# A change to a kernel

A Trainium2 kernel in raw Bass. Each change is traced through the code before it is run; then its result is given, and at the end why.

## The inputs

The reference program's inputs, by name, type and shape:

~~~text
x: float32 [64, 32, 512]
ctx_512: float32 [64, 257, 256]
L0_xattn_Wq: float32 [512, 512]
L0_xattn_Wkv: float32 [1024, 256]
L0_xattn_Wo: float32 [512, 512]
L0_attn_wq: float32 [512, 512]
L0_attn_w_down: float32 [512, 256]
L0_attn_wk_up: float32 [256, 512]
L0_attn_wv_up: float32 [256, 512]
L0_attn_wo: float32 [512, 512]
L0_ffn_Wr: float32 [512, 8]
L0_ffn_W1: float32 [8, 512, 768]
L0_ffn_W2: float32 [8, 768, 512]
L0_ffn_W3: float32 [8, 512, 768]
~~~

## The kernel

This version passes the check below. Parts that the changes do not touch are left out, as marked.

~~~python
from contextlib import ExitStack
import numpy as np
import concourse.bass as bass
from concourse import mybir
from concourse.alu_op_type import AluOpType as ALU
F32 = mybir.dt.float32
F32R = mybir.dt.float32r
I32 = mybir.dt.int32
U32 = mybir.dt.uint32
ACT = mybir.ActivationFunctionType
AX_X = mybir.AxisListType.X
P = 128
# ... lines 13 to 15 left out
def need(eng, sem, value):
    if isinstance(value, int) and value <= 0:
        return
    eng.wait_ge(sem, value)
def peeled(eng, n, body):
    body(0, True, n == 1)
    if n > 2:
        with eng.Fori(1, n - 1) as i:
# ... lines 24 to 37 left out
def block_constants(nc, ctx, no_token, n_tok, tiles):
    ident = ctx.enter_context(nc.sbuf_tensor("ident", [P, P], F32))
    quad_mask = ctx.enter_context(nc.sbuf_tensor("quad_mask", [LAST_ROWS, 4, 32], F32))
    s = ctx.enter_context(nc.semaphore("const_ready"))
    with nc.Block() as block:
        @block.gpsimd
        def _(pool):
            pool.memset(ident[:], 0.0).then_inc(s, 1)
            pool.memset(quad_mask[:], 0.0).then_inc(s, 1)
            pool.wait_ge(s, 2)
            pool.affine_select(out=ident[:], in_=ident[:], compare_op=ALU.not_equal, fill=1.0, base=0,
                               pattern=[[-1, P]], channel_multiplier=1).then_inc(s, 1)
            for n, row in enumerate((0, 4, 8, 12)):
# ... lines 51 to 55 left out
            tiles.constants(pool)
            pool.wait_ge(s, 9)
    return ident, quad_mask
def cross_attention(nc, x_in, ctx_in, Wq, Wkv, Wo, x_res, ident, quad_mask, vlast_dram, spare,
                    spare_x, ahead, beside):
    n_tile = x_res.shape[1]
    C = x_res.shape[2]
# ... lines 63 to 68 left out
    BT = P // HD
    CH = 2
    LAST = CH * P
    assert NK == LAST + 1
    assert LAST_ROWS == BT * NQ
    assert n_tile % 2 == 0 and n_tile >= 6
    KW = LAST + 2
    SCALE = HD ** -0.5
    with ExitStack() as ctx:
        def sb(name, shape, dt=F32):
            return ctx.enter_context(nc.sbuf_tensor(name, shape, dt))
        def sem(name):
            return ctx.enter_context(nc.semaphore(name))
# ... lines 82 to 100 left out
        def statistics(dve, i):
            dve.bn_stats(st6[:], x_res[:, i, :]).then_inc(v_ln, 1)
# ... lines 103 to 107 left out
        def normalise(dve, i):
            need(dve, pe_X, i)
            dve.wait_ge(g_ln, i + 1)
            dve.tensor_scalar(xn, x_res[:, i, :], mv[:, 0:1], rstd[:], ALU.subtract, ALU.mult
# ... lines 112 to 121 left out
        with ExitStack() as setup:
            def sbs(name, shape, dt=F32):
                return setup.enter_context(nc.sbuf_tensor(name, shape, dt))
# ... lines 125 to 134 left out
            zeroed = setup.enter_context(nc.semaphore("w_zeroed"))
# ... lines 136 to 149 left out
            with nc.Block() as block:
                @block.sync
                def _(sp):
                    sp.dma_start(raw_zl[:], ctx_in[:, LAST, :]).then_inc(loaded[3], 16)
                    xt = x_in.rearrange("(i p) c -> p i c", p=P)
                    sp.dma_start(x_res[:, 0, :], xt[:, 0, :]).then_inc(x_first, 16)
# ... lines 156 to 159 left out
                    sp.dma_start(x_res[:, 1:, :], xt[:, 1:, :]).then_inc(x_rest, 16)
# ... lines 161 to 164 left out
                def _(pool):
# ... lines 166 to 170 left out
                    pool.memset(VL[:], 0.0).then_inc(zeroed, 1)
                    pool.wait_ge(zeroed, 1)
                @block.tensor
                def _(pe):
                    for n, (load, blocks, _dst, width) in enumerate(jobs):
# ... lines 176 to 180 left out
                        for o, src in enumerate(blocks):
                            mm = pe.transpose(ring[n % 6][:, o * width:(o + 1) * width], src,
                                              ident[0:src.shape[0], 0:src.shape[0]])
# ... lines 184 to 189 left out
                def _(act):
                    for n, (_load, blocks, (hi, _lo), width) in enumerate(jobs):
# ... lines 192 to 196 left out
                def _(dve):
# ... lines 198 to 200 left out
                    for n, (_load, blocks, (hi, lo), width) in enumerate(jobs[:n_split]):
# ... lines 202 to 214 left out
        PL = sb("PL", [LAST_ROWS, NQ, BT, HD])
        OT_hi, OT_lo = sb("OT_hi", [P, NQ, P], F32R), sb("OT_lo", [P, NQ, P], F32R)
        carrier = sb("xa_carrier", [P, 1])
# ... lines 218 to 231 left out
        def by_pair(eng, tile):
# ... lines 233 to 235 left out
            peeled(eng, n_tile // 2, body)
# ... lines 237 to 240 left out
        with nc.Block() as block:
            @block.sync
            def _(sp):
# ... lines 244 to 264 left out
            def _(pe):
                def turn_z(s, j, i):
                    pe.wait_ge(z_got[j], 16 * i + 16)
                    for k in range(KL):
                        for c in range(CH):
                            at = (k * CH + c) * P
                            mm = pe.transpose(bank_z[:, at:at + P], z_in[j][:, c, k * P:(k + 1) * P], ident[:])
                    mm.then_inc(pe_T, 1)
                def turn_x(i):
                    pe.wait_ge(v_ln, LN * i + 4)
                    for k in range(KC):
                        mm = pe.transpose(bank_o[:, k * P:(k + 1) * P], xn[:, k * P:(k + 1) * P], ident[:])
# ... lines 277 to 292 left out
                def turn_p(s):
                    pe.wait_ge(v_N, s + 1)
                    for c in range(CH):
                        for m in range(NQ):
                            mm = pe.transpose(bank_pt[c][:, m * P:(m + 1) * P], Pr[:, m, c * P:(c + 1) * P], ident[:])
                        mm.then_inc(pe_PT, 1)
                def turn_last(i):
                    pe.transpose(bank_o[0:LAST_ROWS, 0:P], p_last[:].rearrange("p m j -> p (m j)"), ident[:]
# ... lines 301 to 401 left out
            def _(act):
                def z_hi(s):
                    act.wait_ge(pe_T, s + 1)
                    act.copy(zT_hi[:, :, 0:LAST], bank_z[:].rearrange("p (k q) -> p k q", k=KL)).then_inc(a_T, 1)
# ... lines 406 to 408 left out
                def q_out(i, slot, halves):
                    act.wait_ge(pe_Q, 2 * i + max(halves) + 1)
                    at = slice(halves[0] * C // 2, (halves[-1] + 1) * C // 2)
                    act.mul(Qp[slot][:, at], bank_o[:, at], SCALE).then_inc(a_Q, len(halves))
# ... lines 413 to 416 left out
                def qk_hi(s, slot, j, steps):
                    act.wait_ge(a_QK, steps)
# ... lines 419 to 434 left out
                z_hi(0)
# ... lines 436 to 441 left out
                def tile(i, u, first, last, more):
                    for j in range(BT):
# ... lines 444 to 448 left out
                            if m == 0:
                                need(act, pe_PT, 2 * s)
                                need(act, v_R, s)
                            act.activation(Pr[:, m, 0:NK], bank_s[:, m, 0:NK], ACT.Exp, bias=nmax[:, m:m + 1],
                                           scale=1.0, accum_out=rsum[:, m:m + 1]).then_inc(a_E, 1)
                        if j == 0 and some:
                            u_out(s - 1, BT - 1)
                        if not (last and j == BT - 1):
                            t = u if j < BT - 1 else 1 - u
                            qk_hi(s + 1, t, (j + 1) % BT, BT * i + (BT if j < BT - 1 else 2 * BT))
                        if j == 2 and more:
# ... lines 460 to 470 stand in the diff
                        if j >= 2 and more:
                            q_out(i + 2, u, (j - 2,))
                by_pair(act, tile)
                u_out(s_end - 1, BT - 1)
                ot_hi(n_tile - 1)
            @block.vector
            def _(dve):
                def z_lo(s):
                    dve.wait_ge(a_T, s + 1)
                    dve.tensor_tensor(zT_lo[:, :, 0:LAST], bank_z[:].rearrange("p (k q) -> p k q", k=KL),
                                      zT_hi[:, :, 0:LAST].bitcast(F32), ALU.subtract).then_inc(v_T, 1)
# ... lines 482 to 503 left out
                def add_residual(i):
                    dve.wait_ge(pe_OP, i + 1)
                    dve.tensor_tensor(x_res[:, i, :], bank_o[:], x_res[:, i, :], ALU.add).then_inc(v_OP, 1)
# ... lines 507 to 548 left out
            def _(pool):
# ... lines 550 to 554 left out
                def split_z(s, j, i):
                    pool.wait_ge(z_got[j], 16 * i + 16)
                    need(pool, pe_U, s)
                    pool.tensor_tensor(carrier[:], mhalf[:], mhalf[:], ALU.add)
# ... lines 559 to 573 left out
class Steps:
    def __init__(self, sem, names):
        self.sem, self.names, self.next = sem, names.split(), 0
    def done(self, op, name):
        assert self.names[self.next] == name, (name, self.names[self.next])
        self.next = (self.next + 1) % len(self.names)
        return op.then_inc(self.sem, 1)
    def wait(self, eng, i, name):
        need(eng, self.sem, len(self.names) * i + self.names.index(name) + 1)
def statistics(dve, steps, i, suffix, x, st6, mv, waiter):
    dve.memset(waiter[:], 0.0)
    steps.done(dve.bn_stats(st6[:], x), "stats" + suffix)
    steps.wait(dve, i, "stats" + suffix)
    dve.memset(waiter[:], 0.0)
    steps.done(dve.bn_aggr(mv[:], st6[:]), "aggr" + suffix)
    steps.wait(dve, i, "aggr" + suffix)
    steps.done(dve.tensor_scalar(mv[:, 1:2], mv[:, 1:2], EPS, None, ALU.add), "eps" + suffix)
def normalise(dve, steps, pool_steps, i, suffix, x, mv, rstd, out):
    pool_steps.wait(dve, i, "rstd" + suffix)
    steps.done(dve.tensor_scalar(out[:], x, mv[:, 0:1], rstd[:], ALU.subtract, ALU.mult), "xn" + suffix)
class SelfAttentionWeights:
    def __init__(self, nc, ctx, later, wq, w_down, wk_up, wv_up, wo, Wr, rope):
        def sb(name, shape):
            return ctx.enter_context(nc.sbuf_tensor(name, shape, F32))
# ... lines 598 to 601 left out
        self.q, self.o = (within(slot.w13[:].rearrange("p a k c -> p (a k c)"), w) for slot, w in zip(later, (wq, wo)))
        self.k, self.v = (within(slot.w2[:].rearrange("p b c -> p (b c)"), w) for slot, w in zip(later, (wk_up, wv_up)))
        self.down = rows("sa_down", w_down)
        self.router = rows("sa_wr", Wr)
        self.rope = sb("rope_t", [P, 2, rope.shape[1] // 2])
        self.got = ctx.enter_context(nc.semaphore("sa_w_got"))
        self.loads = [(dst, src.rearrange("(k p) c -> p k c", p=P)) for dst, src in (
            (self.q, wq), (self.down[:], w_down), (self.k, wk_up), (self.v, wv_up), (self.o, wo), (self.router[:], Wr))]
        self.loads.append((self.rope[:], rope.rearrange("p (a d) -> p a d", a=2)))
    def load(self, sp):
        for dst, src in self.loads:
# ... lines 613 to 619 stand in the diff
    L = w.down.shape[2]
    KC, KL, NQ, HD, BT = C // P, L // P, C // P, 32, P // Tlen
    NH = C // HD
    SCALE = HD ** -0.5
# ... lines 624 to 632 stand in the diff
        def steps(name, names):
            return Steps(ctx.enter_context(nc.semaphore(name)), names)
        Wdown, Wg, rope_t = w.down, w.router, w.rope
        Wq_hi, Wq_lo = sb("sa_wq_hi", [P, KC, C], F32R), sb("sa_wq_lo", [P, KC, C], F32R)
        Wk_hi, Wk_lo = sb("sa_wk_hi", [P, KL, C], F32R), sb("sa_wk_lo", [P, KL, C], F32R)
        Wv_hi, Wv_lo = sb("sa_wv_hi", [P, KL, C], F32R), sb("sa_wv_lo", [P, KL, C], F32R)
        Wo_hi, Wo_lo = sb("sa_wo_hi", [P, KC, C], F32R), sb("sa_wo_lo", [P, KC, C], F32R)
        split_weights = [(w.q, Wq_hi, Wq_lo), (w.k, Wk_hi, Wk_lo), (w.v, Wv_hi, Wv_lo), (w.o, Wo_hi, Wo_lo)]
        below = sb("below", [P, P])
        ones = sb("ones", [P, P])
        rank8 = sb("rank8", [P, E])
# ... lines 644 to 648 left out
        qraw, kraw = sb("qraw", [P, C]), sb("kraw", [P, C])
        part_cos, part_sin = sb("part_cos", [P, C]), sb("part_sin", [P, C])
        qr, kr = sb("qr", [P, C]), sb("kr", [P, C])
# ... lines 652 to 659 left out
        waiter, carrier = sb("sa_waiter", [P, 1]), sb("sa_carrier", [P, n_tile])
        most = max(n for _, n in groups)
# ... lines 662 to 664 left out
        both = [sb(f"both{g}", [P, n + 1, E]) for g, (_at, n) in enumerate(groups)]
        prior = [sb(f"prior{g}", [P, n + 1, E]) for g, (_at, n) in enumerate(groups)]
# ... lines 667 to 670 left out
        share = val[:, :, :, 1].bitcast(F32)
# ... lines 672 to 676 left out
        n_early = groups[1][0] + groups[1][1]
        sent_early = ctx.enter_context(nc.semaphore("early_tokens_sent"))
        stored = ctx.enter_context(nc.semaphore("rows_stored"))
        kept = ctx.enter_context(nc.semaphore("residual_stored"))
        summed = ctx.enter_context(nc.semaphore("prior_summed"))
        pX, pQ, pL, pK, pV = (steps(n, "done") for n in ("pX", "pQ", "pL", "pK", "pV"))
        pS, pPV, pO, pX2, pG, pR = (steps(n, "done") for n in ("pS", "pPV", "pO", "pX2", "pG", "pR"))
        aX, aH, aQ, aL, aK, aV = (steps(n, "done") for n in ("aX", "aH", "aQ", "aL", "aK", "aV"))
        aE, aO, aX2, aW = (steps(n, "done") for n in ("aE", "aO", "aX2", "aW"))
        vN, vN2 = steps("vN", "stats aggr eps xn"), steps("vN2", "stats aggr eps xn")
        vH, vL, vT = steps("vH", "lo"), steps("vL", "lat"), steps("vT", "qt kt")
        vB = steps("vB", "mx sub sum rec prob pt")
# ... lines 689 to 695 stand in the diff
            return t[:].rearrange("p k c -> p (k c)")
        def chunks(b, n=C):
            return b[:, 0:n].rearrange("p (k q) -> p k q", q=P)
        with nc.Block() as block:
            @block.sync
            def _(sp):
                n_tok = n_tile * P
                xs_t = xs_dram[0:n_tok, :].rearrange("(i p) c -> i p c", p=P)
                out_t = out_dram.rearrange("(i p) c -> i p c", p=P)
                for i in range(n_tile):
                    vA.wait(sp, i, "add")
                    sp.dma_start(out_t[i], x_res[:, i, :]).then_inc(kept, 16)
                    if i == 0:
                        sp.dma_start(xs_dram[n_tok:n_tok + 1, :], x_res[0:1, 0, :]).then_inc(kept, 16)
                    vN2.wait(sp, i, "xn")
                    sp.dma_start(xs_t[i], xn2[:]).then_inc(stored, 16)
                    if i == n_early + 2:
                        sp.wait_ge(w_hi, 4)
                        sp.wait_ge(w_lo, 4)
                        first_tile.load_weights(sp)
                    if i == n_tile - 3:
                        sp.wait_ge(stored, 16 * (i + 1))
                        sp.wait_ge(sent_early, 32 * n_early)
                        first_tile.load_places(sp)
# ... lines 720 to 722 left out
            def _(pe):
                def turn(t):
                    vN.wait(pe, t, "xn")
                    aX.wait(pe, t - 1, "done")
                    for k in range(KC):
                        mm = pe.transpose(b_turn[:, k * P:(k + 1) * P], xn[:, k * P:(k + 1) * P], ident[:])
# ... lines 729 to 747 left out
                def up(bank, hi, lo, t, steps):
# ... lines 749 to 751 left out
                    steps.done(mm, "done")
# ... lines 753 to 760 left out
                def scores(i):
# ... lines 762 to 767 left out
                    pS.done(mm, "done")
                def turn_again(i):
# ... lines 770 to 774 left out
                    for k in range(KC):
                        mm = pe.transpose(b_v[:, k * P:(k + 1) * P], xn2[:, k * P:(k + 1) * P], ident[:])
                    pX2.done(mm, "done")
                def weighted(i):
                    vB.wait(pe, i, "pt")
# ... lines 780 to 795 left out
                def ranks(g):
                    at, n = groups[g]
                    vR.wait(pe, g, "both")
                    last = at + n + LEAD + 1
                    if has(last):
                        aV.wait(pe, last, "done")
                    aX2.wait(pe, min(at + n, n_tile - 2) if g < len(groups) - 1 else n_tile - 1, "done")
# ... lines 803 to 854 left out
                ranks(len(groups) - 2)
                turn_again(n_tile - 1)
                gate(n_tile - 1)
                ranks(len(groups) - 1)
            @block.scalar
            def _(act):
                def weights_hi(n):
                    raw, hi, _lo = split_weights[n]
                    act.copy(flat(hi), flat(raw)).then_inc(w_hi, 1)
                def turned(t):
                    pX.wait(act, t, "done")
                    pL.wait(act, t - 1, "done")
                    vH.wait(act, t - 1, "lo")
                    aX.done(act.copy(xnT[:], chunks(b_turn)), "done")
                def high(t):
                    aX.wait(act, t, "done")
                    pQ.wait(act, t - 1, "done")
                    aH.done(act.copy(xT_hi[:], xnT[:]), "done")
                def queries(t):
                    pQ.wait(act, t, "done")
                    gA.wait(act, t - 1, "q2")
                    aQ.done(act.copy(qraw[:], b_qo[:]), "done")
                def latents(t):
                    pL.wait(act, t, "done")
                    pV.wait(act, t - 1, "done")
                    aL.done(act.copy(latT_hi[:], chunks(b_lat, L)), "done")
                def keys(t):
                    pK.wait(act, t, "done")
                    gA.wait(act, t - 1, "k2")
                    aK.done(act.copy(kraw[:], b_lat[:]), "done")
                def values(t):
                    pV.wait(act, t, "done")
                    pPV.wait(act, t - LEAD, "done")
                    aV.done(act.copy(Vt[:, t % LEAD, :], b_v[:]), "done")
                def turned_again(i):
                    pX2.wait(act, i, "done")
                    pG.wait(act, i - 1, "done")
                    aX2.done(act.copy(xn2T[:], chunks(b_v)), "done")
                def gate(g):
                    n = groups[g][1]
                    vR.wait(act, g, "dl")
                    vR.wait(act, g - 1, "w1")
# ... lines 897 to 916 left out
                for i in range(n_tile):
                    vB.wait(act, i, "sub")
# ... lines 919 to 938 left out
                gate(len(groups) - 2)
                turned_again(n_tile - 1)
                gate(len(groups) - 1)
            @block.vector
            def _(dve):
# ... lines 944 to 947 left out
                def statistics(steps, t, st, m):
                    steps.done(dve.bn_stats(st[:], x_res[:, t, :]), "stats")
                    steps.wait(dve, t, "stats")
                    dve.memset(waiter[:], 0.0)
                    steps.done(dve.bn_aggr(m[:], st[:]), "aggr")
                    steps.wait(dve, t, "aggr")
                    steps.done(dve.tensor_scalar(m[:, 1:2], m[:, 1:2], EPS, None, ALU.add), "eps")
                def normalise(t):
                    pX.wait(dve, t - 1, "done")
                    gN.wait(dve, t, "rstd")
                    vN.done(dve.tensor_scalar(xn[:], x_res[:, t, :], mv[:, 0:1], rstd[:], ALU.subtract, ALU.mult), "xn")
                def normalise_again(i):
# ... lines 960 to 962 left out
                    vN2.done(dve.tensor_scalar(xn2[:], x_res[:, i, :], mvb[:, 0:1], rstdb[:], ALU.subtract, ALU.mult), "xn")
# ... lines 964 to 969 left out
                def turn_heads(i):
                    pS.wait(dve, i - 1, "done")
                    gA.wait(dve, i, "qr")
                    vT.done(dve.transpose(Qt[:].rearrange("p h q -> p (h q)"), qr[:]), "qt")
                    gA.wait(dve, i, "kr")
                    vT.done(dve.transpose(Kt[:].rearrange("p h q -> p (h q)"), kr[:]), "kt")
                def softmax_start(i):
                    s = b_s.rearrange("p (h k) -> p h k", k=Tlen)
                    pS.wait(dve, i, "done")
                    vB.done(dve.tensor_reduce(mx[:], s, AX_X, ALU.max), "mx")
                    vB.wait(dve, i, "mx")
                    vB.done(dve.tensor_tensor(Ex[:], s, mx[:].unsqueeze(2).to_broadcast([P, NH, Tlen]), ALU.subtract), "sub")
                def softmax_end(i):
                    aE.wait(dve, i, "done")
                    vB.done(dve.tensor_reduce(sm[:], Ex[:], AX_X, ALU.add), "sum")
                    vB.wait(dve, i, "sum")
                    vB.done(dve.reciprocal(ri[:], sm[:]), "rec")
                    vB.wait(dve, i, "rec")
                    vB.done(dve.tensor_tensor(Pm[:].rearrange("p (h k) -> p h k", k=Tlen), Ex[:],
                                              ri[:].unsqueeze(2).to_broadcast([P, NH, Tlen]), ALU.mult), "prob")
                    vB.wait(dve, i, "prob")
                    pPV.wait(dve, i - 1, "done")
                    vB.done(dve.transpose(Pt[:].rearrange("p h q -> p (h q)"), Pm[:]), "pt")
# ... lines 993 to 998 left out
                def residual(i):
                    pO.wait(dve, i, "done")
                    vA.done(dve.tensor_tensor(x_res[:, i, :], b_qo[:], x_res[:, i, :], ALU.add), "add")
                    vA.wait(dve, i, "add")
                def logits(i):
                    g = group_of[i]
                    pG.wait(dve, i, "done")
                    vG.done(dve.tensor_copy(lg[g % 2][:, i - groups[g][0], :], b_lat[:, 0:E]), "lg")
                def choose(g):
                    at, n = groups[g]
                    picked = pick_all[:, at:at + n, :].rearrange("p t (c e) -> p t c e", c=2)
# ... lines 1010 to 1013 left out
                    vG.wait(dve, at + n - 1, "lg")
# ... lines 1015 to 1031 left out
                    for t in range(n):
                        if t:
                            dve.wait_ge(summed, sum(m - 1 for _, m in groups[:g]) + t)
# ... lines 1035 to 1038 left out
                def place(g):
                    at, n = groups[g]
                    tiles = slice(at, at + n)
                    picked = pick_all[:, tiles, :].rearrange("p t (c e) -> p t c e", c=2)
# ... lines 1043 to 1045 left out
                    vR.done(dve.reciprocal(share[:, tiles, 0], ex[:, 1, 0:n]), "w0")
                    vR.wait(dve, g, "w0")
                    vR.done(dve.tensor_tensor(share[:, tiles, 1], ex[:, 0, 0:n], share[:, tiles, 0], ALU.mult), "w1")
                    pR.wait(dve, g, "done")
                    vR.done(dve.tensor_tensor(dest[:, 0:n, :], b_v[:, 0:n * E].rearrange("p (t e) -> p t e", e=E),
                                              count[:].unsqueeze(1).to_broadcast([P, n, E]), ALU.add), "dest")
                    vR.wait(dve, g, "dest")
                    vR.done(dve.tensor_tensor(count[:], b_v[:, n * E:(n + 1) * E], count[:], ALU.add), "cnt")
# ... lines 1054 to 1058 left out
                    vR.done(dve.tensor_copy(idx[:, tiles, :], rows[:, 0:n, :]), "idx")
# ... lines 1060 to 1070 left out
                normalise(2)
                low(1)
                latents(1)
                weights_lo(3)
                dve.wait_ge(c_set, 8)
                turn_heads(0)
                low(2)
                statistics(vN, 3, st6, mv)
                normalise(3)
                for i in range(n_tile):
                    if i:
# ... lines 1082 to 1090 stand in the diff
                        statistics(vN, i + LEAD + 2, st6, mv)
                    if has(i + 1):
                        turn_heads(i + 1)
                    attended(i)
                    if has(i + LEAD + 1):
                        low(i + LEAD + 1)
                    if has(i + LEAD + 2):
                        normalise(i + LEAD + 2)
                    if i - 2 in ends:
                        place(ends[i - 2])
                        if ends[i - 2] == 1:
                            vR.wait(dve, 1, "idx")
                            first_tile.pick(dve)
# ... lines 1104 to 1109 left out
                place(len(groups) - 2)
                normalise_again(n_tile - 1)
                logits(n_tile - 1)
                choose(len(groups) - 1)
                place(len(groups) - 1)
            @block.gpsimd
            def _(pool):
                pool.memset(mhalf[:], -0.5).then_inc(c_set, 1)
                pool.memset(ones[:], 1.0).then_inc(c_set, 1)
                pool.wait_ge(c_set, 2)
                def power(steps_in, steps_out, t, mv_, rstd_):
                    steps_in.wait(pool, t, "eps")
                    steps_in.wait(pool, t - 1, "xn")
                    steps_out.done(pool.tensor_tensor(rstd_[:], mv_[:, 1:2], mhalf[:], ALU.pow), "rstd")
                def rotate(t, ready, src, out, name):
                    ready.wait(pool, t, "done")
                    if name == "k":
                        gA.wait(pool, t, "qr")
                    else:
                        gA.wait(pool, t - 1, "kr")
# ... lines 1130 to 1135 stand in the diff
                            part_sin[:].rearrange(pair, h=NH, e=2)[:, :, :, e],
# ... lines 1137 to 1144 stand in the diff
                    vR.wait(pool, group_of[i], "idx")
                    pool.tensor_tensor(carrier[:, i:i + 1], mhalf[:], mhalf[:], ALU.add)
                    for n in range(2):
                        pool.indirect_dma_start(slot_val, bass.IndirectOffsetOnAxis(ap=idx[:, i, n:n + 1], axis=0),
                                                val[:, i, n, :], None).then_inc(sent_early if i < n_early else sent, 16)
                power(vN, gN, 0, mv, rstd)
                power(vN, gN, 1, mv, rstd)
                imprecise = dict(allow_small_or_imprecise_dtypes=True)
                pool.iota(rank8[:], pattern=[[-1, E]], base=E, channel_multiplier=0, **imprecise).then_inc(c_set, 1)
                pool.iota(start8[:], pattern=[[region, E]], base=0, channel_multiplier=0, **imprecise).then_inc(c_set, 1)
                pool.iota(val[:, :, :, 0], pattern=[[P, n_tile], [0, 2]], base=0, channel_multiplier=1).then_inc(c_set, 1)
                pool.wait_ge(c_set, 5)
                pool.tensor_copy(count[:], start8[:]).then_inc(c_set, 1)
                for g, (_at, n) in enumerate(groups):
                    pool.memset(both[g][:, n, :], 0.0)
                    op = pool.memset(prior[g][:, 0, :], 0.0)
                op.then_inc(c_set, 1)
                pool.affine_select(out=below[:], in_=ones[:], compare_op=ALU.is_ge, fill=0.0, base=-1,
                                   pattern=[[1, P]], channel_multiplier=-1).then_inc(c_set, 1)
                pool.wait_ge(c_set, 8)
                w.wait(pool)
                zeroed(pool)
                power(vN, gN, 2, mv, rstd)
                rotate(0, aQ, qraw, qr, "q")
                rotate(0, aK, kraw, kr, "k")
                power(vN, gN, 3, mv, rstd)
# ... lines 1171 to 1191 stand in the diff
    def __init__(self, nc, ctx, E, region, most):
        def sb(name, shape, dt=F32):
            return ctx.enter_context(nc.sbuf_tensor(name, shape, dt))
        self.E, self.region = E, region
        self.n_unit = most // P
        self.n_ask = n_ask = self.PAIRS + self.SINGLES + 1
        self.table = sb("table", [1, 2, n_ask], I32)
        self.head = [sb(f"head{n}", [1, 2], I32) for n in range(self.PICKED)]
        self.begin = sb("t_begin", [P, E])
        self.ids = sb("t_ids", [P, 2, E])
        self.level = sb("t_level", [P, self.n_unit])
# ... lines 1203 to 1210 left out
    def constants(self, pool):
# ... lines 1212 to 1217 left out
        iota(self.level[:], [[P, self.n_unit]], E * self.region)
# ... lines 1219 to 1229 left out
    def scratch(self, nc, ctx):
        def sb(name, shape):
            return ctx.enter_context(nc.sbuf_tensor(name, shape, F32))
# ... lines 1233 to 1246 left out
    def pick(self, dve, count, n):
# ... lines 1248 to 1254 left out
        chain(dve.tensor_tensor(self.left[:], count[:], begin[:], ALU.subtract))
# ... lines 1256 to 1266 left out
    def fill(self, dve, count, part):
# ... lines 1268 to 1273 left out
        if part == 0:
            dve.wait_ge(self.picked, self.PICKED)
            chain(dve.tensor_tensor(self.left[:], count[:], self.begin[:], ALU.subtract))
            chain(dve.tensor_tensor(self.cmp[:], self.left[:].unsqueeze(2).to_broadcast([P, E, self.n_unit]),
                                    self.level[:].unsqueeze(1).to_broadcast([P, E, self.n_unit]), ALU.is_gt))
# ... lines 1279 to 1307 left out
class WeightSlot:
# ... lines 1309 to 1313 left out
    def load(self, sp, W1, W3, W2, e):
        cols = slice(self.c * self.pair * P, (self.c + 1) * self.pair * P)
        for a, src in enumerate((W1, W3)):
            sp.dma_start(self.w13[:, a], src[bass.ds(e, 1), :, cols].rearrange("e (k p) h -> p (e k) h", p=P)
                         ).then_inc(self.got, 16)
        sp.dma_start(self.w2[:], W2[bass.ds(e, 1), cols, :].rearrange("e (b p) w -> p (e b) w", p=P)).then_inc(self.got, 16)
class FirstTile:
    def __init__(self, nc, ctx, tiles, slots, weights, slot_val, xs_dram, xg, count):
        self.tiles, self.slots, self.weights, self.slot_val, self.xs_dram = tiles, slots, weights, slot_val, xs_dram
        self.xg, self.count = xg, count
        self.of_row = ctx.enter_context(nc.sbuf_tensor("of_row0", [P, 2, 2], U32))
        self.carrier = ctx.enter_context(nc.sbuf_tensor("first_carrier", [P, 2], F32))
        self.of_got = ctx.enter_context(nc.semaphore("first_of_got"))
        self.x_got = ctx.enter_context(nc.semaphore("first_x_got"))
    def pick(self, dve):
        self.tiles.pick(dve, self.count, 0)
    def load_weights(self, sp):
        W1, W3, W2 = self.weights
        sp.wait_ge(self.tiles.picked, 1)
        e = sp.value_load(self.tiles.head[0][0:1, 0:1], min_val=0, max_val=W1.shape[0] - 1)
        for slot in self.slots:
            slot.load(sp, W1, W3, W2, e)
    def load_places(self, sp):
        row = sp.value_load(self.tiles.head[0][0:1, 1:2], min_val=0, max_val=self.slot_val.shape[0] - 2 * P)
        sp.dma_start(self.of_row[:].rearrange("p c o -> p (c o)"),
                     self.slot_val[bass.ds(row, 2 * P), :].rearrange("(p c) o -> p (c o)", c=2)).then_inc(self.of_got, 16)
# ... lines 1340 to 1350 stand in the diff
    KC, NH = C // P, H // P
    PAIR = 2
    NS = NH // PAIR
    W = PAIR * P
    ROWS = 2 * P
    n_slot = slot_val.shape[0]
    count = first_tile.count
    table = tiles.table
    N_TRIP = tiles.SINGLES
    N_WORK = 3 * N_TRIP + 2
    assert tiles.PICKED == 2 and tiles.PAIRS == 2 * N_TRIP and N_TRIP >= 3
    SINGLE = 2
    CH = (2, 2, 1)
# ... lines 1364 to 1371 left out
    with ExitStack() as ctx:
        def sb(name, shape, dt=F32):
            return ctx.enter_context(nc.sbuf_tensor(name, shape, dt))
        def steps(name, names):
            return Steps(ctx.enter_context(nc.semaphore(name)), names)
        def steps3(name, of_pair, of_single):
            names = [f"{pos}{n}" for pos, part in enumerate((of_pair, of_pair, of_single)) for n in part.split()]
# ... lines 1379 to 1381 left out
        of_row = [first_tile.of_row] + [sb(f"of_row{pos}", [P, CH[pos], 2], U32) for pos in (1, SINGLE)]
        xg = [first_tile.xg] + [sb(f"xg{pos}", [P, CH[pos], C]) for pos in (1, SINGLE)]
# ... lines 1384 to 1387 left out
        carrier = sb("e_carrier", [P, 1])
# ... lines 1389 to 1397 left out
        pX = steps("pX", "XT")
# ... lines 1399 to 1402 left out
        aW, vW = (steps(n, " ".join(f"p{c}{q}" for c, q in pieces)) for n in ("aW", "vW"))
# ... lines 1404 to 1408 left out
        def part(c, q):
            if q == 2:
                return [t.rearrange("p b w -> p (b w)") for t in (slots[c].w2[:], hi2[:, c], lo2[:, c])]
            return [t.rearrange("p k w -> p (k w)") for t in (slots[c].w13[:, q], hi13[:, c, q], lo13[:, c, q])]
        def pieces_at(t, pos, place, last):
            return [(at, c, q) for ahead, c, q in when[pos].get(place, []) if not (ahead and last)
                    for at in [following(t, pos) if ahead else (t, pos)]]
# ... lines 1416 to 1419 left out
        def by_tile(eng, tile):
# ... lines 1421 to 1423 left out
            peeled(eng, N_TRIP, triple)
            tile(N_TRIP, 0, False, False)
            tile(N_TRIP, 1, False, True)
        with nc.Block() as block:
            @block.sync
            def _(sp):
                def slot_of(t, pos):
                    return bass.ds(tiles.PAIRS + t if pos == SINGLE else 2 * t + pos - tiles.PICKED, 1)
# ... lines 1432 to 1435 left out
                def weights(t, pos, e):
                    for c in range(NS):
                        vW.wait(sp, index(t, pos) - 1, f"p{c}2")
                        slots[c].load(sp, W1, W3, W2, e)
                def places(t, pos, row, used):
# ... lines 1441 to 1443 left out
                    sp.dma_start(of_row[pos][:].rearrange("p c o -> p (c o)"),
                                 slot_val[bass.ds(row, rows), :].rearrange("(p c) o -> p (c o)", c=CH[pos])
                                 ).then_inc(of_got, 16)
                sp.wait_ge(tiles.picked, 2)
                second_e = sp.value_load(tiles.head[1][0:1, 0:1], min_val=0, max_val=E - 1)
                second_row = sp.value_load(tiles.head[1][0:1, 1:2], min_val=0, max_val=n_slot - ROWS)
                sp.wait_ge(sent, 32 * (n_tile - 8))
                places(0, 1, second_row, None)
                def tile(t, pos, first, last):
                    if first:
                        weights(0, 1, second_e)
                        sp.wait_ge(tiles.filled, 1)
# ... lines 1456 to 1458 left out
                    if not last:
                        weights(*following(t, pos), expert_of(*following(t, pos)))
# ... lines 1461 to 1465 left out
            def _(pe):
                def turn(t, pos, first=False):
                    if first:
                        pe.wait_ge(first_tile.x_got, 32)
# ... lines 1470 to 1474 left out
                    for c in range(CH[pos]):
                        for q in range(KC):
                            mm = pe.transpose(bank_x[c][:, q * P:(q + 1) * P], xg[pos][:, c, q * P:(q + 1) * P], ident[:])
# ... lines 1478 to 1524 left out
                def turn_a(t, c):
# ... lines 1526 to 1529 left out
                    for b in range(PAIR):
                        mm = pe.transpose(bank_a[c % 2][:, b * P:(b + 1) * P], af[:, c % 2, b * P:(b + 1) * P], ident[:])
# ... lines 1532 to 1564 left out
            def slot_free(eng, t, pos, c, q):
                tb, pb = before(t, pos)
                at = c if pb == SINGLE else PAIR * c + PAIR - 1
                pM.wait(eng, tb, f"{pb}{'Y' if q == 2 else 'HG'}{at}")
            def x_free(eng, t, pos):
                tb, pb = before(t, pos)
                pM.wait(eng, tb, f"{pb}HG{NS - 1 if pb == SINGLE else NH - 1}")
            def a_free(eng, t, pos, j):
                if j > 1:
                    pM.wait(eng, t, f"{pos}Y{j - 2}")
                else:
                    tb, pb = before(t, pos)
                    pM.wait(eng, tb, last_of("Y", pb, j))
            @block.scalar
            def _(act):
                def split(t, pos, c, q):
                    raw, hi, _lo = part(c, q)
                    act.wait_ge(slots[c].got, 48 * index(t, pos) + 48)
# ... lines 1583 to 1636 left out
            def _(dve):
# ... lines 1638 to 1669 left out
                tiles.pick(dve, count, 1)
                def tile(t, pos, first, last):
# ... lines 1672 to 1689 left out
                    for j in range(NH):
# ... lines 1691 to 1703 left out
                        if first and 1 <= j <= tiles.FILL_PARTS:
                            tiles.fill(dve, count, j - 1)
# ... lines 1706 to 1709 left out
            def _(pool):
                n_carried = 0
                def carry():
                    nonlocal n_carried
                    need(pool, carried, n_carried)
                    pool.tensor_tensor(carrier[:], count[:, 0:1], count[:, 0:1], ALU.add).then_inc(carried, 1)
                    n_carried += 1
                def send(i):
                    for n in range(2):
                        pool.indirect_dma_start(slot_val, bass.IndirectOffsetOnAxis(ap=idx[:, i, n:n + 1], axis=0),
                                                val[:, i, n, :], None).then_inc(sent, 16)
                def gather_x(t, pos):
# ... lines 1722 to 1726 left out
                    for c in range(CH[pos]):
                        pool.indirect_dma_start(xg[pos][:, c, :], None, xs_dram,
                                                bass.IndirectOffsetOnAxis(ap=of_row[pos][:, c, 0:1], axis=0)
                                                ).then_inc(x_got, 16)
                def gather_acc(t, pos):
                    need(pool, acc_put, 16 * chunks(*before(t, pos)))
                    carry()
                    for c in range(CH[pos]):
                        pool.indirect_dma_start(acc[:, c, :], None, out_dram,
                                                bass.IndirectOffsetOnAxis(ap=of_row[pos][:, c, 0:1], axis=0),
                                                bounds_check=n_tok - 1, oob_is_err=False).then_inc(acc_got, 16)
                def scatter_acc(t, pos):
                    for c in range(CH[pos]):
                        pool.wait_ge(vY, chunks(t, pos) - CH[pos] + c + 1)
                        carry()
# ... lines 1742 to 1748 stand in the diff
                gather_x(0, SINGLE)
                scatter_acc(0, 0)
                for n in range(1, N_WORK):
                    t, pos = divmod(n, 3)
                    gather_acc(t, pos)
                    if n + 2 < N_WORK:
                        gather_x(*divmod(n + 2, 3))
                    scatter_acc(t, pos)
                pool.wait_ge(acc_put, 16 * chunks(N_TRIP, 1))
def perceiver_block(nc, x, ctx_512, xWq, xWkv, xWo, wq, w_down, wk_up, wv_up, wo, Wr, W1, W2, W3, rope, out):
    B, T, C = x.shape
# ... lines 1760 to 1766 stand in the diff
    slot_val = nc.dram_tensor("slot_val", (n_slot, 2), U32).ap()
    v_last = nc.dram_tensor("v_last_rows", (B, C), F32).ap()
    out = out.rearrange("b t c -> (b t) c")
    with ExitStack() as ctx:
        def sb(name, shape, dt=F32):
            return ctx.enter_context(nc.sbuf_tensor(name, shape, dt))
        count = sb("count", [P, E])
        val = sb("val", [P, n_tile, 2, 2], U32)
        idx = sb("idx", [P, n_tile, 2], U32)
        no_token = sb("no_token", [P, n_slot // P, 2], U32)
        x_zero = ctx.enter_context(nc.semaphore("xs_zeroed"))
        slots = [WeightSlot(nc, ctx, c, C, 2) for c in range(W1.shape[2] // (2 * P))]
        xg = sb("xg", [P, 2, C])
        tiles = TileTable(nc, ctx, E, region, n_tok)
        first_tile = FirstTile(nc, ctx, tiles, slots, (W1, W3, W2), slot_val, xs, xg, count)
        sent = ctx.enter_context(nc.semaphore("tokens_sent"))
        assert n_slot % P == 0
        def clear_slots(sp):
            sp.dma_start(slot_val.rearrange("(p c) o -> p (c o)", p=P), no_token[:].rearrange("p c o -> p (c o)")
                         ).then_inc(x_zero, 16)
        ident, quad_mask = block_constants(nc, ctx, no_token, n_tok, tiles)
        tiles.scratch(nc, ctx)
        with ExitStack() as attention:
            x_res = attention.enter_context(nc.sbuf_tensor("x_res", [P, n_tile, C], F32))
# ... lines 1791 to 1799 stand in the diff
    import numpy as _np
    import concourse.bacc as _bacc
    from concourse import mybir as _mybir
    from concourse.bass_utils import run_bass_kernel_spmd as _run
    nc = _bacc.Bacc("TRN2", target_bir_lowering=False, num_devices=1)
    arrays, args = {}, []
    for name in _INS:
        a = _np.ascontiguousarray(inputs[name])
        arrays[f"in_{name}_dram"] = a
        args.append(nc.dram_tensor(f"in_{name}_dram", a.shape, _mybir.dt.from_np(a.dtype), kind="ExternalInput").ap())
    B, T, C = inputs['x'].shape
# ... lines 1811 to 1815 left out
~~~

## The check

Each version is built for the chip and then run in the instruction-level simulator with its race detector on. The run must end, and the outputs must be finite and agree with the reference within bounds. A version can fail by a data race, a semaphore race, a deadlock, NaN or inf, wrong values, a read of memory that it has not written, or a refusal by the build. The simulator fills memory that was never written with NaN and refuses most reads of bytes that still belong to an earlier tile. The race detector takes semaphore waits and drains, with what follows from them, as order. Queue order serves between TensorE's matmuls and transposes, except in the row-tile case below; on another engine it does not order a compute instruction's write after an earlier compute instruction's read, whatever the distance. It also counts as data races, when nothing orders them, two engines on one PSUM bank and 32-partition quadrant, reads included; two matmuls from different row tiles of one tiling mode into one bank and quadrant; and two Pool instructions in which different Q7 cores both read or both write the same 16 partitions, the cores being counted from each operand's start partition. A wait on an engine's compute instruction covers its earlier compute instructions. Most reads of SBUF or PSUM bytes last written under another tensor's name are refused, padding included.

## Change 1, to the kernel above

~~~diff
--- before.py
+++ after.py
@@ -460,11 +460,11 @@
                             x_out(i + 2)
                         if j > 0:
                             u_out(s - 1, j - 1)
-                        if not (last and j == BT - 1):
-                            z_hi(s + 1)
                         if step is not None:
                             act.wait_ge(v_QK, s + 1)
                             qk_out(s + AHEAD, step[0], step[1])
+                        if not (last and j == BT - 1):
+                            z_hi(s + 1)
                         if j == 0 and not first:
                             ot_hi(i - 1)
                         pt_hi(s)
@@ -613,7 +613,7 @@
             sp.dma_start(dst, src).then_inc(self.got, 16)
     def wait(self, eng):
         eng.wait_ge(self.got, 16 * len(self.loads))
-def self_attention_and_routing(nc, w, zeroed, first_tile, sent, late_group, x_res, ident, xs_dram, out_dram, slot_val,
+def self_attention_and_routing(nc, w, zeroed, first_tile, sent, late_from, x_res, ident, xs_dram, out_dram, slot_val,
                                val, idx, count, region, Tlen):
     n_tile, C = x_res.shape[1], x_res.shape[2]
     E = w.router.shape[2]
@@ -624,9 +624,11 @@
     assert HD == Tlen
     LEAD = 2
     groups = [(0, 4), (4, 4), (8, 4), (12, 2), (14, 1), (15, 1)]
-    assert sum(n for _, n in groups) == n_tile and groups[-2][0] == late_group
+    assert sum(n for _, n in groups) == n_tile
     group_of = {i: g for g, (at, n) in enumerate(groups) for i in range(at, at + n)}
     ends = {at + n - 1: g for g, (at, n) in enumerate(groups)}
+    SENT_IN = groups[0][1] + 2
+    assert all(n <= groups[0][1] for _, n in groups) and n_tile - SENT_IN <= late_from
     with ExitStack() as ctx:
         def sb(name, shape, dt=F32):
             return ctx.enter_context(nc.sbuf_tensor(name, shape, dt))
@@ -689,7 +691,7 @@
         vO, vA, vG = steps("vO", "ov"), steps("vA", "add"), steps("vG", "lg")
         vR = steps("vR", "top0 eq0 cand0 best0 oh0 less top1 eq1 cand1 best1 oh1 both dl prior e1 w0 w1 dest cnt prod pos idx")
         gN, gN2 = steps("gN", "rstd"), steps("gN2", "rstd")
-        gA = steps("gA", "q1 q2 qr k1 k2 kr")
+        gA = steps("gA", "q1 q2 q3 qr k1 k2 k3 kr")
         def has(i):
             return i < n_tile
         def flat(t):
@@ -1082,9 +1084,9 @@
                         residual(i - 1)
                         statistics(vN2, i - 1, st6b, mvb)
                     softmax_start(i)
+                    softmax_end(i)
                     if i:
                         normalise_again(i - 1)
-                    softmax_end(i)
                     if has(i + LEAD):
                         latents(i + LEAD)
                     if has(i + LEAD + 2):
@@ -1130,6 +1132,7 @@
                     heads = "p (h d) -> p h d"
                     gA.done(pool.tensor_tensor(part_cos[:].rearrange(heads, h=NH), src[:].rearrange(heads, h=NH),
                                                rope_t[:, 0, :].unsqueeze(1).to_broadcast([P, NH, HD]), ALU.mult), name + "1")
+                    gA.wait(pool, t, name + "1")
                     pair = "p (h f e) -> p h f e"
                     for e in range(2):
                         op = pool.tensor_tensor(
@@ -1137,8 +1140,8 @@
                             src[:].rearrange(pair, h=NH, e=2)[:, :, :, 1 - e],
                             rope_t[:, 1, :].rearrange("p (f e) -> p f e", e=2)[:, :, e].unsqueeze(1)
                             .to_broadcast([P, NH, HD // 2]), ALU.mult)
-                    gA.done(op, name + "2")
-                    gA.wait(pool, t, name + "2")
+                        gA.done(op, f"{name}{2 + e}")
+                        gA.wait(pool, t, f"{name}{2 + e}")
                     vT.wait(pool, t - 1, name + "t")
                     gA.done(pool.tensor_tensor(out[:], part_cos[:], part_sin[:], ALU.add), name + "r")
                 def send(i):
@@ -1171,21 +1174,24 @@
                 rotate(1, aQ, qraw, qr, "q")
                 rotate(1, aK, kraw, kr, "k")
                 for i in range(n_tile):
+                    if i == n_tile - 1:
+                        pS.wait(pool, i, "done")
+                        first_tile.gather(pool, n_early * P)
+                    if i - SENT_IN >= 0:
+                        pS.wait(pool, i, "done")
+                        send(i - SENT_IN)
                     if i:
                         power(vN2, gN2, i - 1, mvb, rstdb)
                     if has(i + LEAD):
+                        vB.wait(pool, i, "prob")
                         rotate(i + LEAD, aQ, qraw, qr, "q")
                     if has(i + LEAD + 2):
                         power(vN, gN, i + LEAD + 2, mv, rstd)
                     if has(i + LEAD):
                         rotate(i + LEAD, aK, kraw, kr, "k")
-                    for g, (at, n) in enumerate(groups):
-                        for j in range(n):
-                            if i == min(at + n + 2 + j, n_tile - 1) and at + n + 1 < n_tile:
-                                send(at + j)
-                    if i == n_tile - 2:
-                        first_tile.gather(pool, n_early * P)
                 power(vN2, gN2, n_tile - 1, mvb, rstdb)
+                for j in range(n_tile - SENT_IN, late_from):
+                    send(j)
                 pool.wait_ge(sent_early, 32 * n_early)
 class TileTable:
     PICKED, PAIRS, SINGLES = 2, 14, 7
@@ -1340,11 +1346,11 @@
     def gather(self, pool, n_token):
         pool.wait_ge(self.of_got, 16)
         for c in range(2):
-            pool.tensor_tensor(self.carrier[:, c:c + 1], self.count[:, 0:1], self.count[:, 0:1], ALU.add)
+            pool.tensor_tensor(self.carrier[:, c:c + 1], self.tiles.level[:, 0:1], self.tiles.level[:, 0:1], ALU.add)
             pool.indirect_dma_start(self.xg[:, c, :], None, self.xs_dram[0:n_token, :],
                                     bass.IndirectOffsetOnAxis(ap=self.of_row[:, c, 0:1], axis=0)
                                     ).then_inc(self.x_got, 16)
-def experts(nc, W1, W3, W2, xs_dram, slot_val, out_dram, tiles, slots, first_tile, val, idx, late_group, sent, ident):
+def experts(nc, W1, W3, W2, xs_dram, slot_val, out_dram, tiles, slots, first_tile, val, idx, late_from, sent, ident):
     n_tile = val.shape[1]
     n_tok = n_tile * P
     E, C, H = W1.shape
@@ -1742,7 +1748,7 @@
                         pool.indirect_dma_start(out_dram, bass.IndirectOffsetOnAxis(ap=of_row[pos][:, c, 0:1], axis=0),
                                                 acc[:, c, :], None, bounds_check=n_tok - 1, oob_is_err=False
                                                 ).then_inc(acc_put, 16)
-                for i in range(late_group, n_tile):
+                for i in range(late_from, n_tile):
                     send(i)
                 gather_acc(0, 0)
                 gather_x(0, 1)
@@ -1760,7 +1766,7 @@
     E = Wr.shape[1]
     n_tok = B * T
     n_tile = n_tok // P
-    late_group = n_tile - 2
+    late_from = n_tile - 4
     region = n_tok + 2 * P
     n_slot = E * region + 2 * P
     xs = nc.dram_tensor("xs", (n_tok + 1, C), F32).ap()
@@ -1791,9 +1797,9 @@
             weights = SelfAttentionWeights(nc, attention, slots[1:3], wq, w_down, wk_up, wv_up, wo, Wr, rope)
             cross_attention(nc, x.rearrange("b t c -> (b t) c"), ctx_512, xWq, xWkv, xWo, x_res, ident, quad_mask,
                             v_last, slots[0], xg, weights.load, clear_slots)
-            self_attention_and_routing(nc, weights, lambda eng: eng.wait_ge(x_zero, 16), first_tile, sent, late_group,
+            self_attention_and_routing(nc, weights, lambda eng: eng.wait_ge(x_zero, 16), first_tile, sent, late_from,
                                        x_res, ident, xs, out, slot_val, val, idx, count, region, T)
-        experts(nc, W1, W3, W2, xs, slot_val, out, tiles, slots, first_tile, val, idx, late_group, sent, ident)
+        experts(nc, W1, W3, W2, xs, slot_val, out, tiles, slots, first_tile, val, idx, late_from, sent, ident)
 _INS = ['x', 'ctx_512', 'L0_xattn_Wq', 'L0_xattn_Wkv', 'L0_xattn_Wo', 'L0_attn_wq', 'L0_attn_w_down', 'L0_attn_wk_up',
         'L0_attn_wv_up', 'L0_attn_wo', 'L0_ffn_Wr', 'L0_ffn_W1', 'L0_ffn_W2', 'L0_ffn_W3']
 def kernel(**inputs):
~~~

### Trace

1. Hunks in order.
 - Cross-attention ACT `tile`: `z_hi(s + 1)` (bank_z to zT_hi, a_T) moves behind the `v_QK` wait and `qk_out`.
 - Signature: `late_group` becomes `late_from`.
 - `SENT_IN = groups[0][1] + 2` = 6, with asserts.
 - `gA` goes from 6 names to 8: "q1 q2 q3 qr k1 k2 k3 kr".
 - DVE loop: `softmax_end(i)` now precedes `normalise_again(i - 1)`.
 - Pool `rotate`: a wait after q1/k1, and each of the two part_sin products increments and waits by itself.
 - Pool loop: gather at i = 15, `send(i - 6)` behind pS, a `prob` wait before the q rotation, a tail of sends.
 - `gather`: carrier input becomes `tiles.level`.
 - Late sends from `late_from` = n_tile - 4.

2. Constants. The groups sum to 4+4+4+2+1+1 = 16 = n_tile. The assert 16 - 6 = 10 <= 12 holds; every group size is at most 4. `n_early` = 4 + 4 = 8.

3. Are all tiles sent once? Loop trips i = 6..15 send 0..9, the tail `range(10, 12)` sends 10 and 11, and the experts send 12..15. `sent_early` reaches 32 * 8 = 256 from tiles 0..7 and `sent` reaches 32 * 8 = 256 from tiles 8..15. `sp.wait_ge(sent, 32 * (n_tile - 8))` asks for 256. The counts agree.

4. Is idx ready for each send? `send` waits `vR` "idx" of its group. Group 0 is placed on DVE trip 5 and first needed at Pool trip 6; group 1 on trip 9, needed at 10; group 2 on trip 13, needed at 14. Tiles 12..15 go out after the block, with their places done. These waits can be met.

5. Can the gather at i = 15 lock up? It waits `of_got` 16 from `load_places`, which SP issues in its trip 13 after vN2 "xn" 13, stored 224 and sent_early 256. xn 13 is made on DVE trip 14 and needs gN2 13, from Pool trip 14, earlier in Pool order. send(7) is in Pool trip 13. No circle: DVE trip 15 needs gN2 14, which follows the gather, but the gather needs only pS 15 and trip-14 work.

6. Can `vB.wait(pool, i, "prob")` lock up? On DVE trip i, residual(i-1), statistics(i-1), softmax_start(i) and softmax_end(i) precede it. None of these needs Pool's rotate(i+2). `normalise_again(i-1)` now follows softmax_end and needs gN2 i-1, issued by Pool before the prob wait. turn_heads(i+1) needs rotate(i+1) of Pool trip i-1. This closes on the printed lines.

7. The new carrier input: `tiles.level` is written by `iota` in `block_constants`, under that name, before the block's end. It is an SBUF [P, 1] slice read by Pool, which is legal.

8. ACT move in cross-attention: does z_hi behind `act.wait_ge(v_QK, s + 1)` make a cycle? The DVE and PE orders there are left out, so no fault can be built from this.

9. Now `gA` in detail. Pool's q rotation of tile t now does q1 (reads qraw, count 8t+1), q2 (e = 0, reads qraw elements 1-e = 1, count 8t+2), q3 (e = 1, reads elements 0, count 8t+3), qr (8t+4). In the version before, `gA.done(op, name + "2")` sat after the e loop, so q2 covered both part_sin products.

10. Who overwrites qraw? `queries(t)` on ACT: `pQ.wait(act, t, "done")`, `gA.wait(act, t - 1, "q2")`, then `act.copy(qraw[:], b_qo[:])`. The diff leaves this line alone. The wait is now for 8(t-1)+2, before q3(t-1) has issued: Pool itself waits for q2 before starting e = 1. `keys(t)` has the same form with "k2", while k3 reads kraw afterwards. So the direct guard no longer covers the last reader.

11. Does another chain cover k3? keys(i+2) waits pK(i+2), whose lat operand comes from DVE `latents(i + LEAD)` on trip i, behind `normalise_again(i-1)`. That very likely waits gN2 i-1, the first Pool power of trip i, behind rotate(i+1, k). So the steady state of kraw is probably ordered; the waits in that function are left out.

12. Does another chain cover q3 in the middle? For i = 5, queries(7) against q3(6), in Pool trip 4. Pool's `power(vN, gN, 8)` follows rotate(6, q) there, and DVE `normalise(8)` on trip 4 waits it. ACT's `vB.wait(act, 5, "sub")` comes after that. If queries(7) stands behind that wait, a middle trip is ordered by accident.

13. The last trips lose that. On Pool trip 12 `has(16)` is false, so no power follows rotate(14, q). queries(15) on ACT trip 13, behind sub(13), has no gN line ordering it after q3(14). DVE trip 12 waits gN2 11, which precedes rotate(14, q) in Pool order. ACT's turned_again(12), if earlier in its left-out order, would supply gN2 12.

14. The first trips: queries(1) against q3(0). Pool's prologue runs rotate(0, q), rotate(0, k), power 3, rotate(1, q). The DVE prologue runs low(1) and latents(1) before `turn_heads(0)`, which is the first DVE wait on gA of tile 0. pQ(1) needs low(1), printed before it, and of Pool normalise(2) only waits rstd 2, issued before rotate(0, q). So no printed line but q2(0) orders ACT's copy of tile 1 after Pool's q3(0). The PE and ACT prologue orders are left out.

15. Is this a race to the detector? ACT writes all of qraw while Pool may still read its even elements, on two engines. The separate engines synchronise only through semaphores, as the Trainium skill's architecture overview says, and the q2 wait does not reach q3. It is a write after read with no order, on the same SBUF bytes.

16. Remaining places. Inside `rotate` the next q1 still waits "kr" of t-1 and k1 waits "qr", so part_cos and part_sin are not overwritten early. `turn_heads` waits "qr" and "kr" by name, which follow the new counts.

17. Weighing: the sends, the gather and the reordered softmax hold together. The split of q2 into q2 and q3 leaves ACT's `gA.wait(act, t - 1, "q2")` and `"k2"` one step short. In the prologue, and again near t = 15, nothing printed makes it up. The forecast is a data race on qraw (possibly kraw) between ACT's copy and Pool's second part_sin product; the left-out orders could still close it by accident.

Verdict before the run: it fails with a data race (chance of passing: 14 in 100).

### Result

The version failed with a data race.

~~~text
RaceCondition: Single-core race (core 0)
WRITE(qraw) without proper synchronization with prior op READ(qraw) which is Pool instruction #391, but this WRITE is only synchronized with Pool instructions through #390.
Prior Instruction I-9752 :  PL TensorTensor wait:S[gA]>=2 out=[dt.float32@part_sin_set+1:[[512, 128], [2, 256]]] in=[dt.float32@qraw_set:[[512, 128], [2, 256]], dt.float32@rope_t_set+33:[[64, 128], [0, 16], [2, 16]]] op=AluOpType.mult  update:S[gA]++1
Current Instruction I-8232 : ACT TensorCopy wait:S[gA]>=2 out=[dt.float32@qraw_set:[[512, 128], [1, 512]]] in=[dt.float32@sa_bank1_set:[[512, 128], [1, 512]]]  update:S[aQ]++1
~~~

## Trying a fix

Steps 10 and 14 found it. ACT's `S[gA]>=2` is q2(0), Pool #390; the unordered read, #391, is q3(0), writing `part_sin_set+1`. `queries` must wait for "q3", the last reader of `qraw`; `keys` carries the same slip, so "k2" becomes "k3".

~~~diff
--- before.py
+++ after.py
@@ -875,5 +875,5 @@
                 def queries(t):
                     pQ.wait(act, t, "done")
-                    gA.wait(act, t - 1, "q2")
+                    gA.wait(act, t - 1, "q3")
                     aQ.done(act.copy(qraw[:], b_qo[:]), "done")
                 def latents(t):
@@ -883,5 +883,5 @@
                 def keys(t):
                     pK.wait(act, t, "done")
-                    gA.wait(act, t - 1, "k2")
+                    gA.wait(act, t - 1, "k3")
                     aK.done(act.copy(kraw[:], b_lat[:]), "done")
                 def values(t):
~~~

ACT's copies now wait for 8(t-1)+3 and 8(t-1)+7, which count both reads of `qraw` and `kraw`. Between q2 and q3, or k2 and k3, Pool waits only for its own product, so no new circle of waits arises. The remaining risk is a second fault hidden behind the first, in the moved softmax, the sends or the cross-attention reorder, whose neighbours are partly left out. A pass is likely. Chance of passing: 85 in 100.

The patched version passed the check.

The pass confirms that "q3" closes the race on `qraw`, though not on a chip. The patch cures the fault: the copy again waits for the last product, as before the change, and gives up only the overlap with it. "k3" is right by the same count, but no run tested it alone. The forecast's "both reads of `qraw` and `kraw`" is short by one: three products read each buffer, q1 and k1 included.

## Why change 1 failed

In the passing kernel `gA.done(op, name + "2")` stood after the `e` loop, so "q2" marked the second `part_sin` product, the last reader of `qraw`. ACT's unchanged `gA.wait(act, t - 1, "q2")` then covered every read; after the change "q2" marks only the first `part_sin` product.

The deciding rule is the architecture overview's in the Trainium skill: engines run in parallel and synchronise only through semaphores, and unsynced access to the same memory is a hazard. A chip could likewise overwrite `qraw` while Pool reads it, giving wrong values (not run).

The trace in hindsight. The forecast was right. Steps 10 and 14 decided it: step 10 found the short wait, and step 14 placed it at `queries(1)` against q3(0). Step 11 rested partly on left-out lines of DVE's `normalise_again` and of PE, steps 12 to 14 partly on left-out ACT and PE orders, and step 8 on left-out DVE and PE orders. The failing run settles the doubt of step 14: no hidden line orders the prologue pair. The words "no printed line but q2(0)" in that step are loose, because the wait for q2(0) does not order the copy after q3(0) either. The pass of the patched version bears out steps 3 to 6 on the sends and the locks, and shows that step 8's move makes no fault that the check finds. The `kraw` doubt of step 11 and the late trips of step 13 stay open: the failing run stopped earlier, and the patched version waits for "q3" and "k3" throughout.

To carry over. When a change splits one counted step into several, check every wait by the old name: it must name the step of the last access that it guards, or a later step, unless other waits or drains already give that order.
